# A change to a kernel

A Trainium2 kernel in raw Bass. Each change is traced through the code before it is run; then its result is given, and at the end why.

## The inputs

From the reference program:

~~~python
kernel_name = 'mk_seq_preln_d1_jaxref_r4_3d0f44'
_drawn_inputs = setup_inputs
def setup_inputs(seed: int=0):
    np.random.seed(seed)
    _w = jnp.asarray
    def _L0_attn_setup():
        import jax, jax.numpy as jnp
        import numpy as np
        HIDDEN = 1024
        NUM_HEADS = 32
        HEAD_DIM = HIDDEN // NUM_HEADS
        def _fp8_roundtrip(x):
            return x.astype(jnp.float8_e4m3fn).astype(jnp.float32)
        key = jax.random.key(seed)
        ks = jax.random.split(key, 10)
        B, S = (2, 1024)
        hidden_states = jax.random.normal(ks[0], (B, S, HIDDEN), dtype=jnp.float32)
        scale = 0.02
        def lin(kw, kb):
            w = jax.random.normal(kw, (HIDDEN, HIDDEN), dtype=jnp.float32) * scale
            b = jax.random.normal(kb, (HIDDEN,), dtype=jnp.float32) * scale
            return (w, b)
        wq, bq = lin(ks[1], ks[2])
        wk, bk = lin(ks[3], ks[4])
        wv, bv = lin(ks[5], ks[6])
        wl, bl = lin(ks[7], ks[8])
        wq, bq = (_fp8_roundtrip(wq), _fp8_roundtrip(bq))
        wk, bk = (_fp8_roundtrip(wk), _fp8_roundtrip(bk))
        wv, bv = (_fp8_roundtrip(wv), _fp8_roundtrip(bv))
        return {'hidden_states': hidden_states, 'wq': wq, 'bq': bq, 'wk': wk, 'bk': bk, 'wv': wv, 'bv': bv, 'wl': wl, 'bl': bl}
    _L0_attn_in = _L0_attn_setup()
    def _L0_ffn_setup():
        import jax, jax.numpy as jnp
        import numpy as np
        B, S, D_IN, D_OUT = (2, 512, 1024, 1024)
        E, K, R = (8, 2, 16)
        SCALING = 32.0 / 16.0
        key = jax.random.key(seed)
        ks = jax.random.split(key, 6)
        x = jax.random.normal(ks[0], (B, S, D_IN), dtype=jnp.float32)
        gate_w = jax.random.normal(ks[1], (E, D_IN), dtype=jnp.float32) * 0.02
        base_w = jax.random.normal(ks[2], (D_OUT, D_IN), dtype=jnp.float32) * 0.02
        base_b = jax.random.normal(ks[3], (D_OUT,), dtype=jnp.float32) * 0.02
        lora_A = jax.random.normal(ks[4], (E, R, D_IN), dtype=jnp.float32) * 0.02
        lora_B = jax.random.normal(ks[5], (E, D_OUT, R), dtype=jnp.float32) * 0.02
        return {'x': x, 'gate_w': gate_w, 'base_w': base_w, 'base_b': base_b, 'lora_A': lora_A, 'lora_B': lora_B}
    _L0_ffn_in = _L0_ffn_setup()
    _d = {'L0_attn_hidden_states': _L0_attn_in['hidden_states'], 'L0_attn_wq': _L0_attn_in['wq'], 'L0_attn_bq': _L0_attn_in['bq'], 'L0_attn_wk': _L0_attn_in['wk'], 'L0_attn_bk': _L0_attn_in['bk'], 'L0_attn_wv': _L0_attn_in['wv'], 'L0_attn_bv': _L0_attn_in['bv'], 'L0_attn_wl': _L0_attn_in['wl'], 'L0_attn_bl': _L0_attn_in['bl'], 'L0_ffn_gate_w': _L0_ffn_in['gate_w'], 'L0_ffn_base_w': _L0_ffn_in['base_w'], 'L0_ffn_base_b': _L0_ffn_in['base_b'], 'L0_ffn_lora_A': _L0_ffn_in['lora_A'], 'L0_ffn_lora_B': _L0_ffn_in['lora_B']}
    _x0 = _d['L0_attn_hidden_states']
    _d['L0_attn_hidden_states'] = jax.random.normal(jax.random.fold_in(jax.random.key(seed), 1), (2, 2048, 1024), dtype=_x0.dtype)
    del _x0
    return _d
def setup_inputs(seed=0):
    import zlib
    import numpy as np
    out = dict(_drawn_inputs(seed))
    spreads = {}
    factors = {'L0_attn_bq': 31.796, 'L0_attn_bk': 25.72, 'L0_attn_bv': 8.0, 'L0_ffn_base_b': 3.589}
    for name, (base, spread) in spreads.items():
        noise = np.random.default_rng([zlib.crc32(name.encode()), seed]).standard_normal(out[name].shape)
        drawn = base * np.exp(spread * noise) if base else spread * noise
        out[name] = jnp.asarray(drawn.astype(out[name].dtype))
    for name, factor in factors.items():
        out[name] = (out[name] * factor).astype(out[name].dtype)
    return out
~~~

## The kernel

This version passes the check below. Parts that the changes do not touch are left out, as marked.

~~~python
from contextlib import ExitStack
import concourse.bass as bass
from concourse import mybir
P = 128
QD = 32
NQ = P // QD
HID = 1024
HEADS = 32
HD = HID // HEADS
assert HD == QD and HEADS == QD
KC = HID // P
HALF = 512
NB = HID // HALF
EXPERTS = 8
RANK = 16
ER = EXPERTS * RANK
AG = ER + EXPERTS
LORA_SCALING = 32.0 / 16.0
LN_EPS = 1e-5
X_SCALE_EXP = 8
W_SCALE_EXP = 14
# ... lines 22 to 24 left out
AX = mybir.AxisListType
F32 = mybir.dt.float32
F16 = mybir.dt.float16
I32 = mybir.dt.int32
U32 = mybir.dt.uint32
RMAX = bass.bass_isa.ReduceOp.max
GROUPS = ("k", "q", "v", "base")
def block_kernel(nc, x, wT, agT, lora_b, biases, out):
    T = x.shape[0] // P
    with ExitStack() as ctx:
        def sb(name, shape, dt=F32):
            return ctx.enter_context(nc.sbuf_tensor(name, shape, dt))
        def ps(name, shape, dt=F32):
            return ctx.enter_context(nc.psum_tensor(name, shape, dt))
        def sem(name):
            return ctx.enter_context(nc.semaphore(name))
        w_hi = {g: sb(f"w_hi_{g}", [P, KC, HID], F16) for g in GROUPS}
        w_lo = {g: sb(f"w_lo_{g}", [P, KC, HID], F16) for g in GROUPS}
        ag_hi = sb("ag_hi", [P, KC, AG], F16)
        ag_lo = sb("ag_lo", [P, KC, AG], F16)
        lora_up = sb("lora_up", [P, HID])
        bias = {g: sb(f"bias_{g}", [P, HID]) for g in GROUPS}
        ident = sb("ident", [P, P])
        expert_no = sb("expert_no", [P, EXPERTS])
        eps = sb("eps", [P, 1])
# ... lines 50 to 56 stand in the diff
        w_exp = sb("w_exp", [P, NG], I32)
        w_scale_bits = sb("w_scale_bits", [P, NG], I32)
        w_undo_bits = sb("w_undo_bits", [P, NG], I32)
        w_scale = w_scale_bits[:, :].bitcast(F32)
        w_undo = w_undo_bits[:, :].bitcast(F32)
        lora_scale0 = sb("lora_scale0", [P, 1])
        lora_scale = sb("lora_scale", [P, 1])
        block_diag_len = QD * P
        work = sb("work", [P, block_diag_len + 9 * HID])
        at = [0]
        def carve(n):
# ... lines 68 to 85 stand in the diff
        x2_lo = sb("x2_lo", [P, KC, P], F16)
        low = sb("low", [P, ER])
        low_t = sb("low_t", [P, P])
        stats = sb("stats", [P, 2, 2, 6])
        mv = sb("mv", [P, 2, 2])
        var = sb("var", [P, 2])
        root_var = sb("root_var", [P, 2])
        rstd = sb("rstd", [P, 2])
        top = sb("top", [P, QD])
        den = sb("den", [P, QD])
        inv = sb("inv", [P, QD])
        logits = sb("logits", [P, EXPERTS])
# ... lines 98 to 105 left out
        hot1 = sb("hot1", [P, EXPERTS])
        hot2 = sb("hot2", [P, EXPERTS])
        w_full = sb("w_full", [P, EXPERTS])
        acc = [ps(f"acc{i}", [P, HALF]) for i in range(3)]
        turn_ps = ps("turn_ps", [P, HID])
        attn_ps = ps("attn_ps", [P, HID])
        low_ps = ps("low_ps", [P, HALF])
        w_loaded = [sem(f"w_loaded{k}") for k in range(KC)]
        ag_loaded = sem("ag_loaded")
# ... lines 115 to 126 stand in the diff
        ld_loaded = sem("ld_loaded")
        res_loaded = sem("res_loaded")
        y_stored = sem("y_stored")
        mv1 = sem("mv1")
        var1 = sem("var1")
        root1 = sem("root1")
        rstd1 = sem("rstd1")
        xn1_ready = sem("xn1_ready")
        xt_done = sem("xt_done")
        xhi_ready = sem("xhi_ready")
        xlo_ready = sem("xlo_ready")
        k_acc = sem("k_acc")
        q_acc = sem("q_acc")
        v_acc = sem("v_acc")
        k_biased = sem("k_biased")
        q_biased = sem("q_biased")
        v_biased = sem("v_biased")
        kt_ready = sem("kt_ready")
        qt_ready = sem("qt_ready")
        vt_ready = sem("vt_ready")
        qdiag_ready = sem("qdiag_ready")
        vdiag_ready = sem("vdiag_ready")
        scored = sem("scored")
# ... lines 150 to 155 left out
        pt_ready = sem("pt_ready")
        ctx_acc = sem("ctx_acc")
        ctx_turned = sem("ctx_turned")
        x1_ready = sem("x1_ready")
        mv2 = sem("mv2")
        var2 = sem("var2")
        root2 = sem("root2")
        rstd2 = sem("rstd2")
        xn2_ready = sem("xn2_ready")
        x1_biased = sem("x1_biased")
        x2t_done = sem("x2t_done")
        x2hi_ready = sem("x2hi_ready")
        x2lo_ready = sem("x2lo_ready")
        ag_acc = sem("ag_acc")
# ... lines 170 to 177 left out
        hots_ready = sem("hots_ready")
        full_ready = sem("full_ready")
        low_ready = sem("low_ready")
        low_turned = sem("low_turned")
        lowt_ready = sem("lowt_ready")
# ... lines 183 to 188 stand in the diff
        def pipeline(eng, step, tail):
            step(0, prev=False, nxt=True)
            with eng.Fori(1, T - 1) as t:
                step(t, prev=True, nxt=True)
            step(T - 1, prev=True, nxt=False)
# ... lines 194 to 231 stand in the diff
                                    pattern=[[-1, P]], channel_multiplier=1).then_inc(consts_set, 1)
            for e in range(EXPERTS):
                nc.gpsimd.memset(expert_no[:, e:e + 1], float(e)).then_inc(consts_set, 1)
# ... lines 235 to 276 stand in the diff
                    c = KC // 2
                    nc.scalar.copy(dst[:, h * c:(h + 1) * c, :],
# ... lines 279 to 289 stand in the diff
                nc.scalar.activation(e2[:, :], gap[:, :], ACT.Exp).then_inc(e2_ready, 1)
# ... lines 291 to 322 stand in the diff
                                        ALU.max).then_inc(scale_step, 1)
                dve.wait_ge(scale_step, 2 * j + 1)
# ... lines 325 to 367 stand in the diff
                dve.drain()
                nc.vector.bn_aggr(mv[:, i, :], stats[:, i, :, :].rearrange("p a b -> p (a b)")).then_inc(mean_ready, 1)
            def normalise(t, i, src, rstd_ready, ready):
                dve.wait_ge(rstd_ready, t + 1)
                nc.vector.tensor_scalar(xn, src, mv[:, i, 0:1], rstd[:, i:i + 1], ALU.subtract,
                                        ALU.mult).then_inc(ready, 1)
            def rows_lo(t, dst, hi, hi_ready, ready):
                c = KC // 2
                for h in range(2):
                    dve.wait_ge(hi_ready, 2 * t + h + 1)
                    nc.vector.tensor_tensor(dst[:, h * c:(h + 1) * c, :],
                                            turn_ps[:, h * HALF:(h + 1) * HALF].rearrange("p (k n) -> p k n", k=c),
                                            hi[:, h * c:(h + 1) * c, :], ALU.subtract).then_inc(ready, 1)
            def add_bias(t, n, g, j, bank, acc_done, biased):
                dve.wait_ge(acc_done, 2 * t + n + 1)
                s = slice(n * HALF, (n + 1) * HALF)
                nc.vector.scalar_tensor_tensor(out=ev[:, s], in0=acc[bank][:, :], scalar=w_undo[:, j:j + 1],
                                               in1=bias[g][:, s], op0=ALU.mult, op1=ALU.add).then_inc(biased, 1)
            ev_heads = ev.rearrange("p (h d) -> p h d", h=HEADS)
            dve.wait_ge(ld_loaded, 16)
# ... lines 388 to 393 stand in the diff
                                        ALU.mult)
                dve.drain()
                nc.vector.max(best[:, :], logits[:, :]).then_inc(best_ready, 1)
                dve.wait_ge(best_ready, p + 1)
                nc.vector.tensor_tensor(gap[:, :], best[:, 1:2], best[:, 0:1], ALU.subtract).then_inc(gap_ready, 1)
                nc.vector.max_index(best_at[:, :], best[:, :], logits[:, :]).then_inc(best_found, 1)
# ... lines 400 to 402 left out
                nc.vector.tensor_scalar(e_sum[:, :], e2[:, :], 1.0, None, ALU.add).then_inc(e_summed, 1)
# ... lines 404 to 406 left out
                nc.vector.tensor_tensor(w2[:, :], e2[:, :], w1[:, :], ALU.mult).then_inc(w2_ready, 1)
                dve.wait_ge(no_ready, p + 1)
                nc.vector.tensor_scalar(hot1[:, :], expert_no[:, :], best_no[:, 0:1], w1[:, 0:1], ALU.is_equal,
                                        ALU.mult).then_inc(hots_ready, 1)
                dve.wait_ge(w2_ready, p + 1)
                nc.vector.tensor_scalar(hot2[:, :], expert_no[:, :], best_no[:, 1:2], w2[:, 0:1], ALU.is_equal,
                                        ALU.mult).then_inc(hots_ready, 1)
                dve.wait_ge(hots_ready, 2 * p + 2)
                nc.vector.tensor_tensor(w_full[:, :], hot1[:, :], hot2[:, :], ALU.add).then_inc(full_ready, 1)
                dve.wait_ge(full_ready, p + 1)
                nc.vector.scalar_tensor_tensor(
                    out=low[:, :].rearrange("p (e r) -> p e r", e=EXPERTS),
                    in0=acc[0][:, 0:ER].rearrange("p (e r) -> p e r", e=EXPERTS), scalar=lora_scale[:, 0:1],
                    in1=w_full[:, :].unsqueeze(2).to_broadcast([P, EXPERTS, RANK]),
                    op0=ALU.mult, op1=ALU.mult).then_inc(low_ready, 1)
            def finish(p, n):
                s = slice(n * HALF, (n + 1) * HALF)
                if n == 0:
                    dve.wait_ge(x1_biased, p + 1)
# ... lines 426 to 473 stand in the diff
                nc.vector.reciprocal(inv[:, :], den[:, :]).then_inc(inv_ready, 1)
                dve.wait_ge(inv_ready, t + 1)
                nc.vector.tensor_tensor(s3, s3, inv[:, :].unsqueeze(2).to_broadcast([P, QD, QD]),
                                        ALU.mult).then_inc(prob_ready, 1)
                dve.wait_ge(prob_ready, t + 1)
                if prev:
# ... lines 480 to 601 stand in the diff
    import concourse.bacc as bacc
    from concourse.bass_utils import run_bass_kernel_spmd
    def get(name):
        return np.asarray(inputs[name])
    x = get("L0_attn_hidden_states")
    B, S, D = x.shape
    arrays = {
        "x_dram": x.reshape(B * S, D),
        "wT_dram": np.stack([get("L0_attn_wk").T, get("L0_attn_wq").T, get("L0_attn_wv").T,
                             get("L0_ffn_base_w").T]),
        "agT_dram": np.concatenate([get("L0_ffn_lora_A").reshape(ER, D).T, get("L0_ffn_gate_w").T], axis=1),
# ... lines 613 to 623 left out
~~~

## The check

Each version is built for the chip and then run in the instruction-level simulator with its race detector on. The run must end, and the outputs must be finite and agree with the reference within bounds. A version can fail by a data race, a semaphore race, a deadlock, NaN or inf, wrong values, a read of memory that it has not written, or a refusal by the build. The simulator fills memory that was never written with NaN and refuses most reads of bytes that still belong to an earlier tile. The race detector takes semaphore waits and drains, with what follows from them, as order. Queue order serves between TensorE's matmuls and transposes, except in the row-tile case below; on another engine it does not order a compute instruction's write after an earlier compute instruction's read, whatever the distance. It also counts as data races, when nothing orders them, two engines on one PSUM bank and 32-partition quadrant, reads included; two matmuls from different row tiles of one tiling mode into one bank and quadrant; and two Pool instructions in which different Q7 cores both read or both write the same 16 partitions, the cores being counted from each operand's start partition. A wait on an engine's compute instruction covers its earlier compute instructions. Most reads of SBUF or PSUM bytes last written under another tensor's name are refused, padding included.

## Change 1, to the kernel above

~~~diff
--- before.py
+++ after.py
@@ -50,7 +50,7 @@
         pow_half = sb("pow_half", [P, 1])
         x_scale = sb("x_scale", [P, 1])
         NG = len(GROUPS) + 1
-        w_chunk_max = sb("w_chunk_max", [P, NG, KC])
+        w_chunk_sum = sb("w_chunk_sum", [P, NG, KC])
         w_part_max = sb("w_part_max", [P, NG])
         w_max = sb("w_max", [P, NG])
         w_clamped = sb("w_clamped", [P, NG])
@@ -68,18 +68,26 @@
             at[0] += n
             return work[:, at[0] - n:at[0]]
         stage = work[:, 0:KC * HID].rearrange("p (k n) -> p k n", k=KC)
-        ag_stage = work[:, KC * HID:KC * HID + KC * AG].rearrange("p (k n) -> p k n", k=KC)
+        ag_stage = work[:, 0:KC * AG].rearrange("p (k n) -> p k n", k=KC)
+        AG_CHUNKS = -(-KC * AG // HID)
+        diag = carve(block_diag_len).rearrange("p (t c) -> p t c", t=QD)
+        res = carve(HID)
+        x1 = carve(HID)
+        soft = carve(HID)
+        pt = carve(HID)
+        assert at[0] == KC * HID
         ld = carve(HID)
         xn = carve(HID)
-        res = carve(HID)
-        x1 = carve(HID)
         ev = carve(HID)
         kt = carve(HID)
         turned = carve(HID)
-        soft = carve(HID)
-        pt = carve(HID)
         y = kt
-        diag = carve(block_diag_len).rearrange("p (t c) -> p t c", t=QD)
+        lo_bits = sb("lo_bits", [P, 3])
+        lo_float = sb("lo_float", [P, 1])
+        lo_flag = sb("lo_flag", [P, 1])
+        lo_flag_all = sb("lo_flag_all", [P, 1])
+        lo_flag_int = sb("lo_flag_int", [P, 1], I32)
+        turned3 = turned.rearrange("p (t c) -> p t c", t=QD)
         x_hi = sb("x_hi", [P, KC, P], F16)
         x_lo = sb("x_lo", [P, KC, P], F16)
         x2_hi = sb("x2_hi", [P, KC, P], F16)
@@ -115,12 +123,18 @@
         const_loaded = sem("const_loaded")
         ident_zero = sem("ident_zero")
         consts_set = sem("consts_set")
-        max_chunk = sem("max_chunk")
+        sum_chunk = sem("sum_chunk")
         max_part = sem("max_part")
         max_all = sem("max_all")
         scale_step = sem("scale_step")
         scale_ready = sem("scale_ready")
-        w_hi_done = sem("w_hi_done")
+        undo_ready = sem("undo_ready")
+        w_hi_act = sem("w_hi_act")
+        w_hi_dve = sem("w_hi_dve")
+        lo_step = sem("lo_step")
+        lo_flagged = sem("lo_flagged")
+        lo_reduced = sem("lo_reduced")
+        flag_ready = sem("flag_ready")
         w_lo_done = sem("w_lo_done")
         diag_zero = sem("diag_zero")
         lora_scaled = sem("lora_scaled")
@@ -183,6 +197,7 @@
         base_acc = sem("base_acc")
         base_free = sem("base_free")
         block = ctx.enter_context(nc.Block())
+        ACT_HI = 5
         n_split = NG * KC
         def rows(ap, t):
             return ap[bass.ds(t * P, P), :]
@@ -194,38 +209,47 @@
             tail(T)
         @block.sync
         def _(sp):
+            sp.dma_start(ld, rows(x, 0)).then_inc(ld_loaded, 16)
             for j in range(len(GROUPS)):
                 for k in range(KC):
                     if j:
-                        sp.wait_ge(w_hi_done, (j - 1) * KC + k + 1)
                         sp.wait_ge(w_lo_done, (j - 1) * KC + k + 1)
                     sp.dma_start(stage[:, k, :], wT[j, k * P:(k + 1) * P, :]).then_inc(w_loaded[k], 16)
                 if j == 0:
-                    sp.dma_start(ag_stage, agT.rearrange("(k p) n -> p k n", p=P)).then_inc(ag_loaded, 16)
-                    sp.dma_start(lora_up[:, :], lora_b).then_inc(const_loaded, 16)
                     for b, g in enumerate(GROUPS):
                         sp.dma_start(bias[g][:, :], biases[b:b + 1, :].to_broadcast([P, HID])).then_inc(
                             const_loaded, 16)
-            sp.wait_ge(w_hi_done, n_split)
+                    sp.dma_start(lora_up[:, :], lora_b).then_inc(const_loaded, 16)
+                    sp.wait_ge(xn1_ready, 1)
+                    sp.dma_start(ld, rows(x, 1)).then_inc(ld_loaded, 16)
+            sp.wait_ge(w_lo_done, (len(GROUPS) - 1) * KC + AG_CHUNKS)
+            sp.dma_start(ag_stage, agT.rearrange("(k p) n -> p k n", p=P)).then_inc(ag_loaded, 16)
             sp.wait_ge(w_lo_done, n_split)
-            sp.dma_start(ld, rows(x, 0)).then_inc(ld_loaded, 16)
             sp.dma_start(res, rows(x, 0)).then_inc(res_loaded, 16)
             def store(p):
                 sp.wait_ge(base_free, 2 * p + 4)
                 sp.dma_start(rows(out, p), y).then_inc(y_stored, 16)
             def step(t, prev, nxt):
-                if nxt:
+                if prev and nxt:
                     sp.wait_ge(xn1_ready, t + 1)
                     sp.dma_start(ld, rows(x, t + 1)).then_inc(ld_loaded, 16)
                 if prev:
+                    sp.wait_ge(x1_ready, t)
+                    sp.dma_start(res, rows(x, t)).then_inc(res_loaded, 16)
                     store(t - 1)
-                if nxt:
-                    sp.wait_ge(x1_ready, t + 1)
-                    sp.dma_start(res, rows(x, t + 1)).then_inc(res_loaded, 16)
             pipeline(sp, step, lambda t: store(t - 1))
-            sp.wait_ge(y_stored, 16 * T)
+            sp.wait_ge(y_stored, 16 * (T + 1))
         @block.gpsimd
         def _(pool):
+            def root(t, i, mv_ready, var_ready, root_ready, rstd_ready):
+                pool.wait_ge(mv_ready, t + 1)
+                nc.gpsimd.tensor_tensor(var[:, i:i + 1], mv[:, i, 1:2], eps[:, :], ALU.add).then_inc(var_ready, 1)
+                pool.wait_ge(var_ready, t + 1)
+                nc.gpsimd.tensor_tensor(root_var[:, i:i + 1], var[:, i:i + 1], pow_half[:, :],
+                                        ALU.pow).then_inc(root_ready, 1)
+                pool.wait_ge(root_ready, t + 1)
+                nc.gpsimd.tensor_tensor(rstd[:, i:i + 1], root_var[:, i:i + 1], x_scale[:, :],
+                                        ALU.mult).then_inc(rstd_ready, 1)
             nc.gpsimd.memset(ident[:, :], 0.0).then_inc(ident_zero, 1)
             pool.wait_ge(ident_zero, 1)
             nc.gpsimd.affine_select(out=ident[:, :], in_=ident[:, :], compare_op=ALU.not_equal, fill=1.0, base=0,
@@ -235,42 +259,61 @@
             nc.gpsimd.memset(eps[:, :], LN_EPS).then_inc(consts_set, 1)
             nc.gpsimd.memset(pow_half[:, :], -0.5).then_inc(consts_set, 1)
             nc.gpsimd.memset(x_scale[:, :], 2.0 ** X_SCALE_EXP).then_inc(consts_set, 1)
+            pool.wait_ge(consts_set, EXPERTS + 4)
+            root(0, 0, mv1, var1, root1, rstd1)
             for j in range(NG):
                 pool.wait_ge(max_part, j + 1)
                 nc.gpsimd.partition_all_reduce(w_max[:, j:j + 1], w_part_max[:, j:j + 1], P, RMAX).then_inc(max_all, 1)
-            pool.wait_ge(w_hi_done, n_split)
             pool.wait_ge(w_lo_done, n_split)
             nc.gpsimd.memset(diag, 0.0).then_inc(diag_zero, 1)
-            pool.wait_ge(consts_set, EXPERTS + 4)
-            def root(t, i, mv_ready, var_ready, root_ready, rstd_ready):
-                pool.wait_ge(mv_ready, t + 1)
-                nc.gpsimd.tensor_tensor(var[:, i:i + 1], mv[:, i, 1:2], eps[:, :], ALU.add).then_inc(var_ready, 1)
-                pool.wait_ge(var_ready, t + 1)
-                nc.gpsimd.tensor_tensor(root_var[:, i:i + 1], var[:, i:i + 1], pow_half[:, :],
-                                        ALU.pow).then_inc(root_ready, 1)
-                pool.wait_ge(root_ready, t + 1)
-                nc.gpsimd.tensor_tensor(rstd[:, i:i + 1], root_var[:, i:i + 1], x_scale[:, :],
-                                        ALU.mult).then_inc(rstd_ready, 1)
-            root(0, 0, mv1, var1, root1, rstd1)
             pool.wait_ge(const_loaded, 16 * (len(GROUPS) + 1))
+            def norm2(p):
+                root(p, 1, mv2, var2, root2, rstd2)
+            def base_bias(p):
+                pool.wait_ge(xn2_ready, p + 1)
+                nc.gpsimd.tensor_tensor(x1, x1, bias["base"][:, :], ALU.add).then_inc(x1_biased, 1)
+            def spread(ready):
+                for g in (2, 3):
+                    s = slice(g * QD, (g + 1) * QD)
+                    nc.gpsimd.tensor_copy(diag[s, :, s], turned3[s, :, :]).then_inc(ready, 1)
+                    pool.drain()
             def step(t, prev, nxt):
                 if nxt:
+                    pool.wait_ge(xn1_ready, t + 1)
                     root(t + 1, 0, mv1, var1, root1, rstd1)
-                root(t, 1, mv2, var2, root2, rstd2)
-                pool.wait_ge(xn2_ready, t + 1)
-                nc.gpsimd.tensor_tensor(x1, x1, bias["base"][:, :], ALU.add).then_inc(x1_biased, 1)
-            pipeline(pool, step, lambda t: None)
+                if prev:
+                    norm2(t - 1)
+                pool.drain()
+                pool.wait_ge(diag_zero, 1)
+                pool.wait_ge(qt_ready, t + 1)
+                if prev:
+                    pool.wait_ge(ctx_acc, t)
+                spread(qdiag_ready)
+                if prev:
+                    base_bias(t - 1)
+                else:
+                    pool.wait_ge(lo_flagged, 1)
+                    nc.gpsimd.partition_all_reduce(lo_flag_all[:, :], lo_flag[:, :], P, RMAX).then_inc(lo_reduced, 1)
+                pool.drain()
+                pool.wait_ge(diag_zero, 1)
+                pool.wait_ge(vt_ready, t + 1)
+                pool.wait_ge(scored, t + 1)
+                spread(vdiag_ready)
+            def tail(t):
+                norm2(t - 1)
+                base_bias(t - 1)
+            pipeline(pool, step, tail)
         @block.scalar
         def _(act):
-            def split_hi(dst, src, j):
-                nc.scalar.activation(dst, src, ACT.Copy, scale=w_scale[:, j:j + 1]).then_inc(w_hi_done, 1)
-            for j, g in enumerate(GROUPS):
+            def prepare(j, staged, hi, loaded, count):
+                for k in range(KC):
+                    act.wait_ge(loaded[k], count)
+                    nc.scalar.activation(hi[:, k, :], staged[:, k, :], ACT.Abs,
+                                         accum_out=w_chunk_sum[:, j, k:k + 1]).then_inc(sum_chunk, 1)
                 act.wait_ge(scale_ready, j + 1)
-                for k in range(KC):
-                    split_hi(w_hi[g][:, k, :], stage[:, k, :], j)
-            act.wait_ge(scale_ready, NG)
-            for k in range(KC):
-                split_hi(ag_hi[:, k, :], ag_stage[:, k, :], NG - 1)
+                for k in range(ACT_HI):
+                    nc.scalar.activation(hi[:, k, :], staged[:, k, :], ACT.Copy,
+                                         scale=w_scale[:, j:j + 1]).then_inc(w_hi_act, 1)
             def rows_hi(t, dst, done, ready):
                 for h in range(2):
                     act.wait_ge(done, 2 * t + h + 1)
@@ -279,11 +322,13 @@
                                    turn_ps[:, h * HALF:(h + 1) * HALF].rearrange("p (k n) -> p k n", k=c)
                                    ).then_inc(ready, 1)
             def spread(ready):
-                src = turned.rearrange("p (t c) -> p t c", t=QD)
-                for g in range(NQ):
+                for g in (0, 1):
                     s = slice(g * QD, (g + 1) * QD)
-                    nc.scalar.copy(diag[s, :, s], src[s, :, :]).then_inc(ready, 1)
+                    nc.scalar.copy(diag[s, :, s], turned3[s, :, :]).then_inc(ready, 1)
             rows_hi(0, x_hi, xt_done, xhi_ready)
+            for j, g in enumerate(GROUPS):
+                prepare(j, stage, w_hi[g], w_loaded, 16 * (j + 1))
+            prepare(NG - 1, ag_stage, ag_hi, [ag_loaded] * KC, 16)
             act.wait_ge(diag_zero, 1)
             def gate_exp(p):
                 act.wait_ge(gap_ready, p + 1)
@@ -291,32 +336,36 @@
             def low_copy(p):
                 act.wait_ge(low_turned, p + 1)
                 nc.scalar.copy(low_t[:, :], low_ps[:, 0:P]).then_inc(lowt_ready, 1)
-            def dense_side(p):
-                rows_hi(p, x2_hi, x2t_done, x2hi_ready)
-                gate_exp(p)
-                low_copy(p)
             def step(t, prev, nxt):
-                if prev:
-                    dense_side(t - 1)
                 act.wait_ge(qt_ready, t + 1)
                 if prev:
                     act.wait_ge(ctx_acc, t)
                 spread(qdiag_ready)
+                if prev:
+                    rows_hi(t - 1, x2_hi, x2t_done, x2hi_ready)
+                    gate_exp(t - 1)
                 if nxt:
                     act.wait_ge(v_acc, 2 * t + 2)
                     rows_hi(t + 1, x_hi, xt_done, xhi_ready)
+                if prev:
+                    low_copy(t - 1)
                 act.wait_ge(shifted, t + 1)
                 nc.scalar.activation(soft, soft, ACT.Exp, scale=SCORE_SCALE).then_inc(exped, 1)
                 act.wait_ge(vt_ready, t + 1)
                 act.wait_ge(scored, t + 1)
                 spread(vdiag_ready)
-            pipeline(act, step, lambda t: dense_side(t - 1))
+            def tail(t):
+                rows_hi(t - 1, x2_hi, x2t_done, x2hi_ready)
+                gate_exp(t - 1)
+                low_copy(t - 1)
+            pipeline(act, step, tail)
         @block.vector
         def _(dve):
             nc.vector.memset(low[:, :], 0.0).then_inc(base_free, 2)
-            def scales(j):
-                dve.wait_ge(max_chunk, sum(chunks[:j + 1]))
-                nc.vector.tensor_reduce(w_part_max[:, j:j + 1], w_chunk_max[:, j, 0:chunks[j]], AX.X,
+            nc.vector.memset(logits[:, :], 0.0).then_inc(y_stored, 16)
+            def prepare(j, staged, hi, lo):
+                dve.wait_ge(sum_chunk, KC * (j + 1))
+                nc.vector.tensor_reduce(w_part_max[:, j:j + 1], w_chunk_sum[:, j, :], AX.X,
                                         ALU.max).then_inc(max_part, 1)
                 dve.wait_ge(max_all, j + 1)
                 nc.vector.tensor_scalar(w_clamped[:, j:j + 1], w_max[:, j:j + 1], 2.0 ** -90, None,
@@ -325,43 +374,47 @@
                 nc.vector.tensor_single_scalar(w_exp[:, j:j + 1], w_clamped[:, j:j + 1].bitcast(I32), 0x7F800000,
                                                ALU.bitwise_and).then_inc(scale_step, 1)
                 dve.wait_ge(scale_step, 2 * j + 2)
+                nc.vector.tensor_scalar(w_scale_bits[:, j:j + 1], w_exp[:, j:j + 1], -1.0,
+                                        float((W_SCALE_EXP + 254) << 23), ALU.mult, ALU.add).then_inc(scale_ready, 1)
                 nc.vector.tensor_scalar(w_undo_bits[:, j:j + 1], w_exp[:, j:j + 1],
                                         float((W_SCALE_EXP + X_SCALE_EXP) << 23), None, ALU.subtract
                                         ).then_inc(undo_ready, 1)
-                nc.vector.tensor_scalar(w_scale_bits[:, j:j + 1], w_exp[:, j:j + 1], -1.0,
-                                        float((W_SCALE_EXP + 254) << 23), ALU.mult, ALU.add).then_inc(scale_ready, 1)
-            undo_ready = sem("undo_ready")
-            chunks = [KC] * len(GROUPS) + [1]
-            def split_lo(dst, src, hi, j):
-                nc.vector.scalar_tensor_tensor(out=dst, in0=src, scalar=w_scale[:, j:j + 1], in1=hi,
-                                               op0=ALU.mult, op1=ALU.subtract).then_inc(w_lo_done, 1)
-            for j, g in enumerate(GROUPS):
+                dve.wait_ge(scale_ready, j + 1)
+                for k in range(ACT_HI, KC):
+                    nc.vector.tensor_scalar(hi[:, k, :], staged[:, k, :], w_scale[:, j:j + 1], None,
+                                            ALU.mult).then_inc(w_hi_dve, 1)
                 for k in range(KC):
-                    dve.wait_ge(w_loaded[k], 16 * (j + 1))
-                    nc.vector.tensor_reduce(w_chunk_max[:, j, k:k + 1], stage[:, k, :], AX.X, ALU.max,
-                                            apply_absolute_value=True).then_inc(max_chunk, 1)
-                scales(j)
-                if j == len(GROUPS) - 1:
-                    dve.wait_ge(ag_loaded, 16)
-                    nc.vector.tensor_reduce(w_chunk_max[:, NG - 1, 0:1], ag_stage, AX.XY, ALU.max,
-                                            apply_absolute_value=True).then_inc(max_chunk, 1)
-                    scales(NG - 1)
-                for k in range(KC):
-                    dve.wait_ge(w_hi_done, j * KC + k + 1)
-                    dve.wait_ge(scale_ready, j + 1)
-                    split_lo(w_lo[g][:, k, :], stage[:, k, :], w_hi[g][:, k, :], j)
-            for k in range(KC):
-                dve.wait_ge(w_hi_done, len(GROUPS) * KC + k + 1)
-                split_lo(ag_lo[:, k, :], ag_stage[:, k, :], ag_hi[:, k, :], NG - 1)
-            dve.wait_ge(undo_ready, NG)
-            nc.vector.tensor_tensor(lora_scale0[:, :], w_undo[:, NG - 1:NG], w_scale[:, NG - 2:NG - 1],
-                                    ALU.mult).then_inc(lora_scaled, 1)
-            dve.wait_ge(lora_scaled, 1)
-            nc.vector.tensor_scalar(lora_scale[:, :], lora_scale0[:, :], 2.0 ** X_SCALE_EXP * LORA_SCALING, None,
-                                    ALU.mult).then_inc(lora_scaled, 1)
-            dve.wait_ge(lora_scaled, 2)
-            dve.wait_ge(const_loaded, 16 * (len(GROUPS) + 1))
-            dve.wait_ge(consts_set, EXPERTS + 4)
+                    if k < ACT_HI:
+                        dve.wait_ge(w_hi_act, j * ACT_HI + k + 1)
+                    else:
+                        dve.wait_ge(w_hi_dve, j * (KC - ACT_HI) + k - ACT_HI + 1)
+                    nc.vector.scalar_tensor_tensor(out=lo[:, k, :], in0=staged[:, k, :],
+                                                   scalar=w_scale[:, j:j + 1], in1=hi[:, k, :], op0=ALU.mult,
+                                                   op1=ALU.subtract).then_inc(w_lo_done, 1)
+            def prepare_group(g):
+                j = GROUPS.index(g)
+                prepare(j, stage, w_hi[g], w_lo[g])
+            def prepare_experts():
+                prepare(NG - 1, ag_stage, ag_hi, ag_lo)
+                dve.wait_ge(undo_ready, NG)
+                nc.vector.tensor_tensor(lora_scale0[:, :], w_undo[:, NG - 1:NG], w_scale[:, NG - 2:NG - 1],
+                                        ALU.mult).then_inc(lora_scaled, 1)
+                dve.wait_ge(lora_scaled, 1)
+                nc.vector.tensor_scalar(lora_scale[:, :], lora_scale0[:, :], 2.0 ** X_SCALE_EXP * LORA_SCALING,
+                                        None, ALU.mult).then_inc(lora_scaled, 1)
+                dve.wait_ge(lora_scaled, 2)
+            def flag_low_parts():
+                for j, g in enumerate(("k", "q", "v")):
+                    nc.vector.tensor_reduce(lo_bits[:, j:j + 1],
+                                            w_lo[g][:, :, :].rearrange("p k n -> p (k n)").bitcast(I32), AX.X,
+                                            ALU.max, apply_absolute_value=True).then_inc(lo_step, 1)
+                dve.wait_ge(lo_step, 3)
+                nc.vector.tensor_reduce(lo_float[:, :], lo_bits[:, :], AX.X, ALU.max).then_inc(lo_step, 1)
+                dve.wait_ge(lo_step, 4)
+                nc.vector.tensor_scalar(lo_flag[:, :], lo_float[:, :], 0.0, None, ALU.not_equal).then_inc(lo_flagged, 1)
+            def publish_flag():
+                dve.wait_ge(lo_reduced, 1)
+                nc.vector.tensor_copy(lo_flag_int[:, :], lo_flag_all[:, :]).then_inc(flag_ready, 1)
             def ln_stats(i, src, mean_ready):
                 for h in range(2):
                     nc.vector.bn_stats(stats[:, i, h, :], src[:, h * HALF:(h + 1) * HALF])
@@ -388,6 +441,10 @@
             ln_stats(0, ld, mv1)
             normalise(0, 0, ld, rstd1, xn1_ready)
             rows_lo(0, x_lo, x_hi, xhi_ready, xlo_ready)
+            prepare_group("k")
+            prepare_group("q")
+            dve.wait_ge(const_loaded, 16 * (len(GROUPS) + 1))
+            dve.wait_ge(consts_set, EXPERTS + 4)
             def gating(p):
                 dve.wait_ge(ag_acc, p + 1)
                 nc.vector.tensor_scalar(logits[:, :], acc[0][:, ER:AG], w_undo[:, NG - 1:NG], None,
@@ -426,48 +483,76 @@
                 dve.wait_ge(base_acc, 2 * p + n + 1)
                 nc.vector.scalar_tensor_tensor(out=y[:, s], in0=acc[1 + n][:, :], scalar=w_undo[:, NG - 2:NG - 1],
                                                in1=x1[:, s], op0=ALU.mult, op1=ALU.add).then_inc(base_free, 1)
+            def attention_end(p):
+                dve.wait_ge(ctx_acc, p + 1)
+                nc.vector.transpose(ev_heads, attn_ps[:, :].rearrange("p (t h) -> p h t", t=QD)
+                                    ).then_inc(ctx_turned, 1)
+                dve.wait_ge(ctx_turned, p + 1)
+                dve.wait_ge(res_loaded, 16 * (p + 1))
+                dve.wait_ge(base_free, 2 * p + 2)
+                nc.vector.tensor_tensor(x1, ev, res, ALU.add).then_inc(x1_ready, 1)
+                dve.wait_ge(x1_ready, p + 1)
+            def norm2(p):
+                dve.wait_ge(xt_done, 2 * p + 2)
+                normalise(p, 1, x1, rstd2, xn2_ready)
             def step(t, prev, nxt):
                 add_bias(t, 0, "k", 0, 0, k_acc, k_biased)
-                add_bias(t, 1, "k", 0, 1, k_acc, k_biased)
                 if nxt:
                     dve.wait_ge(ld_loaded, 16 * (t + 2))
                     ln_stats(0, ld, mv1)
+                add_bias(t, 1, "k", 0, 1, k_acc, k_biased)
                 dve.wait_ge(k_biased, 2 * t + 2)
+                if prev:
+                    dve.wait_ge(y_stored, 16 * t)
                 nc.vector.transpose(kt.rearrange("p (t h) -> p h t", t=QD), ev_heads).then_inc(kt_ready, 1)
+                dve.wait_ge(kt_ready, t + 1)
+                if prev:
+                    attention_end(t - 1)
+                else:
+                    prepare_group("v")
+                add_bias(t, 0, "q", 1, 2, q_acc, q_biased)
+                if prev:
+                    ln_stats(1, x1, mv2)
+                add_bias(t, 1, "q", 1, 0, q_acc, q_biased)
+                dve.wait_ge(q_biased, 2 * t + 2)
+                if prev:
+                    dve.wait_ge(vdiag_ready, NQ * t)
+                nc.vector.transpose(turned.rearrange("p (t h) -> p h t", t=QD), ev_heads).then_inc(qt_ready, 1)
+                if prev:
+                    norm2(t - 1)
+                else:
+                    prepare_group("base")
+                    prepare_experts()
+                dve.wait_ge(qt_ready, t + 1)
+                add_bias(t, 0, "v", 2, 1, v_acc, v_biased)
                 if prev:
                     rows_lo(t - 1, x2_lo, x2_hi, x2hi_ready, x2lo_ready)
                 if nxt:
                     if prev:
                         dve.wait_ge(x2t_done, 2 * t)
                     normalise(t + 1, 0, ld, rstd1, xn1_ready)
-                dve.wait_ge(kt_ready, t + 1)
-                add_bias(t, 0, "q", 1, 2, q_acc, q_biased)
-                if prev:
-                    gating(t - 1)
-                add_bias(t, 1, "q", 1, 1, q_acc, q_biased)
-                dve.wait_ge(q_biased, 2 * t + 2)
-                if prev:
-                    dve.wait_ge(vdiag_ready, NQ * t)
-                nc.vector.transpose(turned.rearrange("p (t h) -> p h t", t=QD), ev_heads).then_inc(qt_ready, 1)
-                dve.wait_ge(qt_ready, t + 1)
-                add_bias(t, 0, "v", 2, 2, v_acc, v_biased)
-                add_bias(t, 1, "v", 2, 0, v_acc, v_biased)
+                add_bias(t, 1, "v", 2, 2, v_acc, v_biased)
                 dve.wait_ge(v_biased, 2 * t + 2)
                 dve.wait_ge(qdiag_ready, NQ * (t + 1))
                 nc.vector.transpose(turned.rearrange("p (t d) -> p d t", t=QD),
                                     ev.rearrange("p (h d) -> p d h", h=HEADS)).then_inc(vt_ready, 1)
+                dve.wait_ge(vt_ready, t + 1)
+                if prev:
+                    gating(t - 1)
                 if nxt:
                     dve.wait_ge(v_acc, 2 * t + 2)
                     rows_lo(t + 1, x_lo, x_hi, xhi_ready, xlo_ready)
+                if not prev:
+                    flag_low_parts()
                 dve.wait_ge(scored, t + 1)
                 scores = attn_ps[:, :].rearrange("p (t c) -> p t c", t=QD)
                 s3 = soft.rearrange("p (t c) -> p t c", t=QD)
                 nc.vector.tensor_reduce(top[:, :], scores, AX.X, ALU.max).then_inc(top_ready, 1)
                 dve.wait_ge(top_ready, t + 1)
-                if prev:
-                    dve.wait_ge(pt_ready, t)
                 nc.vector.tensor_tensor(s3, scores, top[:, :].unsqueeze(2).to_broadcast([P, QD, QD]),
                                         ALU.subtract).then_inc(shifted, 1)
+                if prev:
+                    finish(t - 1, 0)
                 dve.wait_ge(exped, t + 1)
                 nc.vector.tensor_reduce(den[:, :], s3, AX.X, ALU.add).then_inc(den_ready, 1)
                 dve.wait_ge(den_ready, t + 1)
@@ -480,122 +565,151 @@
                     dve.wait_ge(ctx_acc, t)
                 nc.vector.transpose(pt, soft).then_inc(pt_ready, 1)
                 if prev:
-                    finish(t - 1, 0)
                     finish(t - 1, 1)
-                dve.wait_ge(vt_ready, t + 1)
-                dve.wait_ge(ctx_acc, t + 1)
-                nc.vector.transpose(ev_heads, attn_ps[:, :].rearrange("p (t h) -> p h t", t=QD)
-                                    ).then_inc(ctx_turned, 1)
-                dve.wait_ge(ctx_turned, t + 1)
-                dve.wait_ge(res_loaded, 16 * (t + 1))
-                if prev:
-                    dve.wait_ge(base_free, 2 * t + 2)
-                nc.vector.tensor_tensor(x1, ev, res, ALU.add).then_inc(x1_ready, 1)
-                dve.wait_ge(x1_ready, t + 1)
+                else:
+                    publish_flag()
+                dve.wait_ge(pt_ready, t + 1)
+            def tail(t):
+                attention_end(t - 1)
                 ln_stats(1, x1, mv2)
-                if nxt:
-                    dve.wait_ge(xt_done, 2 * t + 4)
-                normalise(t, 1, x1, rstd2, xn2_ready)
-                if prev:
-                    dve.wait_ge(y_stored, 16 * t)
-            def tail(t):
+                norm2(t - 1)
                 rows_lo(t - 1, x2_lo, x2_hi, x2hi_ready, x2lo_ready)
                 gating(t - 1)
+                dve.wait_ge(y_stored, 16 * t)
                 finish(t - 1, 0)
                 finish(t - 1, 1)
             pipeline(dve, step, tail)
         @block.tensor
         def _(pe):
             pe.wait_ge(consts_set, EXPERTS + 4)
-            pe.wait_ge(w_hi_done, n_split)
-            pe.wait_ge(w_lo_done, n_split)
-            pe.wait_ge(const_loaded, 16 * (len(GROUPS) + 1))
             def turn_rows(t, xn_ready, done):
                 pe.wait_ge(xn_ready, t + 1)
                 for k in range(KC):
                     mm = nc.tensor.transpose(turn_ps[:, k * P:(k + 1) * P], xn[:, k * P:(k + 1) * P], ident[:, :])
                     if k % (KC // 2) == KC // 2 - 1:
                         mm.then_inc(done, 1)
-            def product(dst, hi, lo, w_h, w_l, cols, more=False):
+            def attend_one(moving, i):
+                return nc.tensor.matmul(attn_ps[:, i * QD:(i + 1) * QD], diag[:, i, :],
+                                        moving[:, i * QD:(i + 1) * QD], start=True, stop=True)
+            def project(t, g, n, bank, done, any_low, moving=None, first=0, attended=None):
+                cols = slice(n * HALF, (n + 1) * HALF)
+                dst = acc[bank][:, :]
                 for k in range(KC):
-                    nc.tensor.matmul(dst, hi[:, k, :], w_h[:, k, cols], start=(k == 0), stop=False)
-                    nc.tensor.matmul(dst, hi[:, k, :], w_l[:, k, cols], start=False, stop=False)
-                    mm = nc.tensor.matmul(dst, lo[:, k, :], w_h[:, k, cols], start=False,
-                                          stop=(k == KC - 1 and not more))
-                return mm
-            def project(g, n, bank, done):
-                product(acc[bank][:, :], x_hi, x_lo, w_hi[g], w_lo[g],
-                        slice(n * HALF, (n + 1) * HALF)).then_inc(done, 1)
+                    nc.tensor.matmul(dst, x_hi[:, k, :], w_hi[g][:, k, cols], start=(k == 0), stop=False)
+                    if moving is not None:
+                        attend_one(moving, first + k)
+                if any_low is None:
+                    for k in range(KC):
+                        nc.tensor.matmul(dst, x_hi[:, k, :], w_lo[g][:, k, cols], start=False, stop=False)
+                else:
+                    with pe.If(any_low > 0):
+                        for k in range(KC):
+                            nc.tensor.matmul(dst, x_hi[:, k, :], w_lo[g][:, k, cols], start=False, stop=False)
+                for k in range(KC):
+                    mm = nc.tensor.matmul(dst, x_lo[:, k, :], w_hi[g][:, k, cols], start=False, stop=(k == KC - 1))
+                    if k == KC - 1:
+                        mm.then_inc(done, 1)
+                    if moving is not None:
+                        small = attend_one(moving, first + KC + k)
+                if attended is not None:
+                    small.then_inc(attended, 1)
             def experts(p):
                 pe.wait_ge(x2hi_ready, 2 * p + 2)
                 pe.wait_ge(x2lo_ready, 2 * p + 2)
-                product(acc[0][:, 0:AG], x2_hi, x2_lo, ag_hi, ag_lo, slice(0, AG)).then_inc(ag_acc, 1)
+                dst = acc[0][:, 0:AG]
+                for k in range(KC):
+                    nc.tensor.matmul(dst, x2_hi[:, k, :], ag_hi[:, k, :], start=(k == 0), stop=False)
+                    nc.tensor.matmul(dst, x2_hi[:, k, :], ag_lo[:, k, :], start=False, stop=False)
+                    mm = nc.tensor.matmul(dst, x2_lo[:, k, :], ag_hi[:, k, :], start=False, stop=(k == KC - 1))
+                mm.then_inc(ag_acc, 1)
             def turn_low(p):
                 pe.wait_ge(low_ready, p + 1)
                 nc.tensor.transpose(low_ps[:, 0:P], low[:, :], ident[:, :]).then_inc(low_turned, 1)
-            def dense(p, n):
-                s = slice(n * HALF, (n + 1) * HALF)
-                product(acc[1 + n][:, :], x2_hi, x2_lo, w_hi["base"], w_lo["base"], s, more=True)
+            def dense(n, moving=None, tokens=range(0)):
+                cols = slice(n * HALF, (n + 1) * HALF)
+                dst = acc[1 + n][:, :]
+                parts = ((x2_hi, w_hi["base"]), (x2_hi, w_lo["base"]), (x2_lo, w_hi["base"]))
+                for m in range(3 * KC):
+                    rows_part, w_part = parts[m % 3]
+                    nc.tensor.matmul(dst, rows_part[:, m // 3, :], w_part[:, m // 3, cols], start=(m == 0),
+                                     stop=False)
+                    if m < len(tokens):
+                        small = attend_one(moving, tokens[m])
+                        if tokens[m] == QD - 1:
+                            small.then_inc(scored, 1)
+            def dense_lora(p):
                 pe.wait_ge(lowt_ready, p + 1)
-                nc.tensor.matmul(acc[1 + n][:, :], low_t[:, :], lora_up[:, s], start=False,
-                                 stop=True).then_inc(base_acc, 1)
-            def attend(moving):
-                m = moving.rearrange("p (t c) -> p t c", t=QD)
-                for i in range(QD):
-                    mm = nc.tensor.matmul(attn_ps[:, i * QD:(i + 1) * QD], diag[:, i, :], m[:, i, :],
-                                          start=True, stop=True)
-                return mm
+                for n in range(NB):
+                    nc.tensor.matmul(acc[1 + n][:, :], low_t[:, :], lora_up[:, n * HALF:(n + 1) * HALF],
+                                     start=False, stop=True).then_inc(base_acc, 1)
+            def context_ready(p):
+                pe.wait_ge(vdiag_ready, NQ * (p + 1))
+                pe.wait_ge(pt_ready, p + 1)
             turn_rows(0, xn1_ready, xt_done)
+            any_low = [None]
             def step(t, prev, nxt):
                 pe.wait_ge(xhi_ready, 2 * t + 2)
                 pe.wait_ge(xlo_ready, 2 * t + 2)
-                if prev:
-                    pe.wait_ge(v_biased, 2 * t)
-                project("k", 0, 0, k_acc)
+                if not prev:
+                    pe.wait_ge(w_lo_done, KC)
+                else:
+                    pe.wait_ge(q_biased, 2 * t)
+                project(t, "k", 0, 0, k_acc, any_low[0])
                 if prev:
                     pe.wait_ge(base_free, 2 * t - 1)
-                project("k", 1, 1, k_acc)
+                    context_ready(t - 1)
+                project(t, "k", 1, 1, k_acc, any_low[0], moving=pt if prev else None)
+                if prev:
+                    pe.wait_ge(base_free, 2 * t)
+                else:
+                    pe.wait_ge(w_lo_done, 2 * KC)
+                project(t, "q", 0, 2, q_acc, any_low[0], moving=pt if prev else None, first=2 * KC,
+                        attended=ctx_acc if prev else None)
+                pe.wait_ge(k_biased, 2 * t + 2)
+                project(t, "q", 1, 0, q_acc, any_low[0])
+                if not prev:
+                    pe.wait_ge(w_lo_done, 3 * KC)
+                project(t, "v", 0, 1, v_acc, any_low[0])
                 if prev:
                     turn_rows(t - 1, xn2_ready, x2t_done)
-                if prev:
-                    pe.wait_ge(base_free, 2 * t)
-                project("q", 0, 2, q_acc)
-                pe.wait_ge(k_biased, 2 * t + 2)
-                if prev:
+                pe.wait_ge(q_biased, 2 * t + 1)
+                project(t, "v", 1, 2, v_acc, any_low[0])
+                if prev:
+                    pe.wait_ge(q_biased, 2 * t + 2)
                     experts(t - 1)
-                project("q", 1, 1, q_acc)
-                pe.wait_ge(q_biased, 2 * t + 1)
-                project("v", 0, 2, v_acc)
-                if prev:
-                    turn_low(t - 1)
                 if nxt:
                     if prev:
                         pe.wait_ge(x2lo_ready, 2 * t)
                     turn_rows(t + 1, xn1_ready, xt_done)
-                if prev:
-                    pe.wait_ge(low_ready, t)
-                project("v", 1, 0, v_acc)
                 pe.wait_ge(kt_ready, t + 1)
                 pe.wait_ge(qdiag_ready, NQ * (t + 1))
                 if prev:
                     pe.wait_ge(ctx_turned, t)
-                attend(kt).then_inc(scored, 1)
-                if prev:
-                    pe.wait_ge(q_biased, 2 * t + 2)
-                    dense(t - 1, 0)
                     pe.wait_ge(v_biased, 2 * t + 1)
-                    dense(t - 1, 1)
-                pe.wait_ge(vdiag_ready, NQ * (t + 1))
-                pe.wait_ge(pt_ready, t + 1)
-                attend(pt).then_inc(ctx_acc, 1)
+                    dense(0, kt, range(3 * KC))
+                    turn_low(t - 1)
+                    pe.wait_ge(v_biased, 2 * t + 2)
+                    dense(1, kt, range(3 * KC, QD))
+                    dense_lora(t - 1)
+                else:
+                    for i in range(QD):
+                        small = attend_one(kt, i)
+                    small.then_inc(scored, 1)
+                    pe.wait_ge(flag_ready, 1)
+                    any_low[0] = pe.value_load(lo_flag_int[0:1, 0:1], min_val=0, max_val=1)
             def tail(t):
+                context_ready(t - 1)
+                for i in range(QD):
+                    small = attend_one(pt, i)
+                small.then_inc(ctx_acc, 1)
                 turn_rows(t - 1, xn2_ready, x2t_done)
-                pe.wait_ge(v_biased, 2 * t)
+                pe.wait_ge(low_ready, t - 1)
                 experts(t - 1)
+                pe.wait_ge(base_free, 2 * t)
+                dense(0)
                 turn_low(t - 1)
-                pe.wait_ge(base_free, 2 * t)
-                dense(t - 1, 0)
-                dense(t - 1, 1)
+                dense(1)
+                dense_lora(t - 1)
             pipeline(pe, step, tail)
 def kernel(**inputs):
     import numpy as np
~~~

### Trace

1. Hunks in order.
   - `w_chunk_max` becomes `w_chunk_sum`.
   - `work` is re-carved: `diag` (4 HID), `res`, `x1`, `soft`, `pt` lie inside `stage`; `ld`, `xn`, `ev`, `kt`, `turned` lie above it. `ag_stage` starts at 0. Five small `lo_*` tensors appear.
   - Semaphores: `sum_chunk`, `w_hi_act`, `w_hi_dve`, `lo_*`, `flag_ready`; `undo_ready` moves.
   - SP: `ld` is loaded early, `ag_stage` late, `res` shifts by a tile, `y_stored` gets 16 extra.
   - Pool: `root` is earlier, and it spreads groups 2 and 3 with drains.
   - ACT: Abs sums, five of eight high chunks, groups 0 and 1 of the spread.
   - DVE: weight preparation is spread through step 0; `attention_end`, `norm2` and `gating` move to the next step.
   - PE: new banks, interleaved attention matmuls, a conditional low product.

2. Carve. 4096 + 4·1024 = 8192 = `KC * HID`, so the assert holds; five more give 13·1024 = `block_diag_len + 9 * HID`. `ag_stage` is 8·136 = 1088 columns, so `AG_CHUNKS` is 2. SP waits `w_lo_done` 24+2 = 26, base chunks 0 and 1. Each low op follows `w_hi_act`, and `sum_chunk` precedes it, so ACT's reads are done too.

3. Does anything inside `stage` get written before 40 low parts? `diag` memset and the first `res` load wait `n_split` = 40. DVE writes `soft`, `pt`, `x1` only after `prepare_experts()`, whose `lora_scaled` waits cover its own earlier stage reads. Closed.

4. `hi` is written twice: Abs, then the scaled value. ACT's second write waits `scale_ready`, which DVE reaches only after `sum_chunk` 8(j+1). DVE's chunks 5 to 7 follow the same wait. `w_undo` is read by `add_bias`; DVE's `w_hi_dve` wait, on a later instruction of its own, covers that write.

5. Are sums valid as scales? A row sum is at least its maximum, so nothing overflows. With a sum near 16 the scale is about 2^10; typical weights become about 16, low parts about 2^-8, well above fp16's 2^-24 step. fp8-rounded k, q, v are exact in `hi`, so their low parts are zero; where a low part is not zero, the flag is 1. The skip is harmless either way.

6. Step 0 for deadlock. PE turns tile 0; ACT `rows_hi`, DVE `rows_lo`. SP's chunks of group j wait group j-1's low parts. DVE prepares k and q, PE projects k at `w_lo_done` 8 and q at 16; DVE biases k, prepares v, biases q, prepares base and experts. ACT prepares in the same order with nothing from DVE beyond `scale_ready`. Pool reduces five times, clears `diag`, then `root(1)` needs `mv1` 2, issued after the first k bias. `spread(qdiag_ready)` lets vt go; `flag_low_parts` precedes `scored`, Pool reduces the flag, `publish_flag` comes at the end, PE loads it. No cycle.

7. Middle step t=5 for order. PE: k0, k1, q0 (ctx 4 done), q1, v0, turn x2 rows 4, v1, experts 4, turn x rows 6, dense 4 with scores. DVE: `attention_end(4)` after kt, stats, `norm2(4)` after qt, v bias, `rows_lo`, `normalise(6)`, gating 4. ACT: spread, x2 rows, `gate_exp`, x rows 6, `low_copy`, Exp. Each producer stands before its consumer; `finish(4, 0)` needs `dense_lora`, whose `low_copy` precedes ACT's `shifted` wait. No cycle.

8. `norm2(p)` waits `xt_done` 2p+2; at t=5, p=4 gives 10, yet `xn` held tile 5, whose turn ends at 12. Is the overwrite racing? DVE's `rows_lo(5)` in step 4 waited `xhi_ready` 12, which ACT gave after `xt_done` 12. The weak wait is backed by that chain. `normalise(6)` waits `x2t_done` 10, tile 4's turn.

9. Banks, t=5. acc0: k0 follows `q_biased` 10 and, through `turn_low`, `low_ready`; q1 follows `k_biased` 12; experts follow `q_biased` 12. acc1: k1 waits `base_free` 9 = 2+2·3+1, `finish(3,0)`; v0 follows `k_biased`; dense 0 waits `v_biased` 11. acc2: q0 waits 10; v1 waits `q_biased` 11; dense 1 waits `v_biased` 12. At t=1 acc1's v0 is covered by `xlo_ready` 4. `turn_ps` is guarded by `xlo_ready` and `x2lo_ready`. `attn_ps`: context waits `pt_ready`, scores wait `ctx_turned`. Single-shot attention groups lie in other banks than the open accumulations, so their `first_mm` clears do not touch those; the Trainium skill's PSUM page limits the clear to the written bank and quadrants.

10. Interleaved indices: k1 covers tokens 0 to 15, q0 16 to 31, `ctx_acc` on the last. dense 0 covers 0 to 23, dense 1 24 to 31, `scored` at 31. Whole.

11. Pool quadrants. A copy starting at partition 64 uses other cores than a full-width op on those partitions. `pool.drain()` stands before each `spread` and after each copy; the diag memset is also before a drain. Nothing unordered remains.

12. Shared semaphores. `qdiag_ready` takes two increments each from ACT and Pool. ACT's next pair needs the next qt, after DVE's wait on all 4(t+1), so a threshold needs exactly those four. `vdiag_ready` is fenced by DVE's `NQ * t` wait. `y_stored`: the memset gives 16; step t waits 16t, meaning stores through t-2; a further store needs a later `finish`. The last waits are 16T on DVE and 16(T+1) on SP, matching T stores.

13. Same-engine writes after reads on DVE. `ev`: `kt_ready`, `x1_ready`, `qt_ready`, `vt_ready` stand before each rewrite. `soft`: the removed `pt_ready` wait is replaced by `pt_ready` t+1 at step end. `x1`: `base_free` 2p+2. `turned`: both diag waits. `x2_hi` on ACT: `ctx_acc` t covers the previous dense.

14. Tail: `low_ready` T-1 frees acc0; `base_free` 2T frees acc1 and acc2; `y_stored` 16T frees `y`. `res` loads total T, `res_loaded` 16T matches.

15. Legality: Pool copies are SBUF to SBUF; Abs accumulates into fp32; the low bitcast is 8192 fp16 to 4096 int32. `pe.value_load` and `pe.If` depend on the builder, which the Trainium skill does not say. Space growth is a few dozen bytes.

16. Weighing: no fault stands. The riskiest access is `norm2` writing `xn`, closed by `dve.wait_ge(hi_ready, 2 * t + h + 1)` in `rows_lo`. What remains is the register conditional and the unseen lines. A pass is forecast.

Verdict before the run: it passes the check (chance of passing: 80 in 100).

### Result

The version passed the check.

## Why change 1 passed

A near version failed with a semaphore race:

~~~text
SemaphoreRace: The program ends on core 0 but no engine of the core is ordered after these semaphore increments. Wait for each on core 0 before the program ends (a plain Pool drain also waits for Pool's own DMAs):
  semaphore $129 y_stored: SP (I-164) (incremented it to 528)
~~~

From that version to this one:

~~~diff
--- before.py
+++ after.py
@@ -239,5 +239,5 @@
                     store(t - 1)
             pipeline(sp, step, lambda t: store(t - 1))
-            sp.wait_ge(y_stored, 16 * T)
+            sp.wait_ge(y_stored, 16 * (T + 1))
         @block.gpsimd
         def _(pool):
~~~

The place most easily broken is the count of `y_stored`. The change adds `nc.vector.memset(logits[:, :], 0.0).then_inc(y_stored, 16)`, so every value on that semaphore is 16 higher. With 2·2048 rows and `P = 128`, `T` is 32; the memset and 32 stores end at 16 + 32·16 = 528. The old closing wait of `16 * T` is 512, which the memset and 31 stores already meet.

The near version kept that wait. Its message names `y_stored` and SP's increment "to 528", which fits the store of the last tile: no engine of the core is ordered after it when the program ends. The message states the rule for the increments it lists, here that of SP's last store: wait for each before the program ends. `sp.wait_ge(y_stored, 16 * (T + 1))` asks for exactly 528. In the kernel before the change no memset fed the semaphore, so `16 * T` already covered all 32 stores.

The DVE waits use the offset on purpose. At step t, `dve.wait_ge(y_stored, 16 * t)` stands for the memset and t−1 stores, through tile t−2, before `kt`, which is also `y`, is rewritten. At t = 1 the memset alone meets it. In the tail 512 means 31 stores, so tile 30 has left `y` before `finish` writes tile 31.

The trace in hindsight. The forecast was right. Step 1 is false in one detail: `gating(t - 1)` already ran in the step after its tile before the change, and it only moves later within that step; `attention_end` and `norm2` do move to the next step. Nothing later rests on that detail. Step 12 decided the risk the near version exposes: it sets 16 for the memset, reads 16t as stores through t−2, and pairs the closing SP wait of 16(T+1) with T stores; 528 agrees. Step 16 instead ranked the `xn` overwrite of step 8 as riskiest; its chain recounts correctly, since `rows_lo(5)` waits `xhi_ready` 11 and 12, beyond the weak `xt_done` 10. Step 15 left `pe.value_load` and `pe.If` to the builder, and the pass settles that doubt for build and simulator. Step 16's reference to unseen lines is settled for the simulator only; nothing here was run on a chip.

To carry over. When a change pre-increments a semaphore that also counts stores, recount every wait on it, and check that the closing wait equals the total of all increments, so that the last store is waited for before the program ends.
